# Three-layer graph network: gathered edge sums, weight products, row normalisation

A Trainium2 kernel in raw Bass, and a series of changes to it. Each change is traced through the code, then its result is given.

For each of three layers the Pool queue gathers source rows by indirect DMA into the ten slots of `raw`, using indices that the scalar queue copies into the two halves of `idx_ring`. The vector queue builds one-hot blocks in `oh`, and PE multiplies them with the rows into `sum_ps`, one window of 64 targets at a time. At a window's end the scalar and vector queues add the two halves into `agg`; PE transposes it and multiplies it by `W`, and the vector queue finishes the tile in `X`. Layers 0 and 2 normalise the tile; layer 1 applies Relu into the two-slot `hbuf`, which the sync queue stores to `rows32[1]` while it reloads `X`. Semaphores whose counts run on from layer to layer, such as `slot_full`, `slot_read`, `root_added` and `h_stored`, order the hand-overs in the layers.

## The inputs

The reference program's inputs, by name, type and shape:

~~~text
x: float32 [6250, 512]
src: int32 [100000]
dst: int32 [100000]
L0_gnn_t_emb: float32 [256]
L0_gnn_W: float32 [512, 512]
L0_gnn_b: float32 [512]
L0_gnn_Wt: float32 [256, 512]
L0_gnn_bt: float32 [512]
L1_gnn_Wl1: float32 [512, 512]
L1_gnn_Wr1: float32 [512, 512]
L1_gnn_b1: float32 [512]
L1_gnn_Wl2: float32 [512, 512]
L1_gnn_Wr2: float32 [512, 512]
L1_gnn_b2: float32 [512]
~~~

## The kernel

This version passes the check below. Parts that the changes do not touch are left out, as marked.

~~~python
import concourse.bass as bass
from concourse import mybir
from contextlib import ExitStack
def gnn_resnorm(nc, x, src, dst, t_emb, w0, b0, wt, bt, wl1t, wr1t, b1, wl2t, wr2t, b2, out):
    fp32, bf16 = mybir.dt.float32, mybir.dt.bfloat16
    i32, i16 = mybir.dt.int32, mybir.dt.int16
    ALU, ACT = mybir.AluOpType, mybir.ActivationFunctionType
    N, D = x.shape
    E = src.shape[0]
    P = 128
    T = -(-N // P)
    TAIL = N - (T - 1) * P
    KD = D // P
    KE = t_emb.shape[0] // P
    EPS = 1e-5
    H = P // 2
    WT = 2 * T
    WIN_BITS = 127
    assert WT + 1 <= WIN_BITS
    CH = 2
    GROUP = CH * P
    SLOTS = 10
    HR = 5
    REAL = -(-E // GROUP)
    NG = REAL + 1
    NBLK = REAL // SLOTS
    TAIL_GROUP = NBLK * SLOTS
    assert REAL == TAIL_GROUP + 1 and NBLK % 2 == 1
    NC = NG * CH
    QC = 7
    CQ = NC // QC
    NW = TAIL_GROUP // HR
    SB = -(-NG // P)
    PR = 2
    SORT_GAP = 6500
    HID = 2
    LAG = 3
    FIN_AT, DEV_AT, NORM_AT = 3, 4, 6
    NL = 3
    EC = -(-E // P)
    TWOS = [(t, min(2, T // 7 - t % (T // 7))) for t in range(T) if t % (T // 7) % 2 == 0]
    PAIRS = len(TWOS) // 7
    assert len(TWOS) == 7 * PAIRS
    HB = 34
    EPAD = NG * GROUP
    NB, BT = 7, T // 7
    assert EC % HB == 0 and NB * BT == T and EC // HB % 2 == 1
    assert CQ * QC == NC and CQ <= P and EPAD > P * EC
    ctx = ExitStack()
    with ctx:
        def sb(name, shape, dt, scope=ctx):
            return scope.enter_context(nc.sbuf_tensor(name, shape, dt))
        def pb(name, shape, dt):
            return ctx.enter_context(nc.psum_tensor(name, shape, dt))
        def sem(name):
            return ctx.enter_context(nc.semaphore(name))
        src_rows = nc.dram_tensor("src_rows", [NG, GROUP], i32, kind="Internal").ap()
        dst_rows = nc.dram_tensor("dst_rows", [NG, GROUP], i32, kind="Internal").ap()
        table0 = nc.dram_tensor("table0", [T * P, D], fp32, kind="Internal").ap()
        rows32 = [nc.dram_tensor(f"rows32_{n}", [(T + 3) * P, D], fp32, kind="Internal").ap() for n in range(1, NL)]
        tables = [table0] + rows32
        X = sb("X", [P, T, D], fp32)
        idx_tab = sb("idx_tab", [P, (NBLK + 1) * SLOTS * CH], fp32)
        dst_tab = sb("dst_tab", [P, NC], i16)
        dst_end = sb("dst_end", [P, CH], fp32)
        win_base = sb("win_base", [P, WT + 1], fp32)
        ended = sb("ended", [1, 1 + NG], i32)
        halves = sb("halves", [1, 2 + NW], i32)
        end_at = sb("end_at", [1, WT], i32)
        dst_rel = sb("dst_rel", [P, (NBLK + 1) * SLOTS * CH], bf16)
        rooted = sb("rooted", [1, 2 + NW], i32)
        b_all = sb("b_all", [P, D], fp32)
        ones = sb("ones", [P, P], fp32)
# ... lines 74 to 81 left out
        eps = sb("eps", [P, 1], fp32)
        unsorted = sb("unsorted", [1, 8], i32)
        idx_ring = sb("idx_ring", [P, 2 * SLOTS * CH], i32)
        early = ExitStack()
        dst_nat = sb("dst_nat", [P, EC], i32, early)
        dst_hi_i = sb("dst_hi_i", [P, EC], i32, early)
        dst_lo_i = sb("dst_lo_i", [P, EC], i32, early)
        dst_hi = sb("dst_hi", [P, EC], bf16, early)
        dst_lo = sb("dst_lo", [P, EC], bf16, early)
        iota_lo = sb("iota_lo", [P, P, HB], bf16, early)
        oh_lo = sb("oh_lo", [P, 2, P, HB], bf16, early)
        oh_hi = sb("oh_hi", [P, 2, T, HB], bf16, early)
        dst_next = sb("dst_next", [P, EC], i32, early)
        own_win_i = sb("own_win_i", [P, EC], i32, early)
        next_win_i = sb("next_win_i", [P, EC], i32, early)
        own_win = sb("own_win", [P, EC], bf16, early)
        next_win = sb("next_win", [P, EC], bf16, early)
        falls = sb("falls", [P, EC], bf16, early)
        fall_sum = sb("fall_sum", [P, 1], fp32, early)
        hpad = sb("hpad", [1, EPAD - E], i32, early)
        early.close()
        mid = ExitStack()
        dst_f = sb("dst_f", [P, NC], fp32, mid)
        ended_f = sb("ended_f", [P, SB * P], fp32, mid)
        assert 4 * (NC + SB * P) <= 4 * SLOTS * CH * H + 4 * CH * H
        stage = sb("stage", [P, 2, BT, D], fp32, mid)
        cnt = sb("cnt", [P, T], fp32, mid)
        n_w = sb("n_w", [P, T, 2], fp32, mid)
        end_w = sb("end_w", [P, WT], fp32, mid)
        grp_f = sb("grp_f", [P, 2, WT], fp32, mid)
        grp_i = sb("grp_i", [P, 2, WT], i32, mid)
        grp_s = sb("grp_s", [P, 2, WT], i32, mid)
        end_g = sb("end_g", [P, WT], fp32, mid)
        iota_w = sb("iota_w", [P, WT + 1], fp32, mid)
        iota_s = sb("iota_s", [P, SB], fp32, mid)
        pick = sb("pick", [P, SB + 2, WT], fp32, mid)
        ended_s = sb("ended_s", [P, SB], fp32, mid)
        ended_h = sb("ended_h", [P, 1], fp32, mid)
        ended_t = sb("ended_t", [P, 1], fp32, mid)
        rooted_w = sb("rooted_w", [P, 2], fp32, mid)
        half_last = sb("half_last", [P, 1], fp32, mid)
        src_nat = sb("src_nat", [P, QC, P], i32, mid)
        drow_nat = sb("drow_nat", [P, QC, P], i32, mid)
        src_f = sb("src_f", [P, QC, P], fp32, mid)
        drow_f = sb("drow_f", [P, QC, P], fp32, mid)
        late_wt = sb("late_wt", [P, KE, D], fp32, mid)
        tcol = sb("tcol", [P, KE, 2], fp32, mid)
        bin_row = sb("bin_row", [P, D], fp32, mid)
        mid.close()
        oh = sb("oh", [P, SLOTS, CH, H], fp32)
        oh_next = sb("oh_next", [P, CH, H], fp32)
        W = sb("W", [P, 2, KD, D], fp32)
        selfbuf = sb("selfbuf", [P, D], fp32)
        agg = sb("agg", [P, D], fp32)
        selfT = sb("selfT", [P, D], fp32)
        aggT = sb("aggT", [P, D], fp32)
        hbuf = sb("hbuf", [P, HID, D], fp32)
        junk = sb("junk", [P, D], fp32)
        half_sum = sb("half_sum", [H, D], fp32)
        sort = ExitStack()
        sort_gap = sb("sort_gap", [P, SORT_GAP], fp32, sort)
        sort_src = sb("sort_src", [P, EC], i32, sort)
        sort_dst = sb("sort_dst", [P, EC], i32, sort)
        sort_tile_i = sb("sort_tile_i", [P, EC], i32, sort)
        sort_tile = sb("sort_tile", [P, EC], fp32, sort)
        sort_skip = sb("sort_skip", [P, EC], fp32, sort)
# ... lines 148 to 151 left out
        place = sb("place", [P, 1], fp32, sort)
        place_i = sb("place_i", [P, 1], i32, sort)
        edge_val = sb("edge_val", [P, 2], i32, sort)
        sort.close()
        raw = sb("raw", [P, SLOTS, CH, D], fp32)
        sum_ps = pb("sum_ps", [P, D], fp32)
        aggT_ps = pb("aggT_ps", [P, D], fp32)
# ... lines 159 to 163 left out
        tmp_ps = [prod_ps[:, n * D:(n + 1) * D] for n in range(PR)] + [iota_ps, sum_ps[:, 0:D]]
        names = """edges_copied pad_made dst_loaded x_loaded consts_made oh_ready oh_used hist_done deg_made
            total_ps rows_loaded rows_cast src_ps dst_ps tabs_made loads_done bias_ps b0_made b0_all_ps bias_made x_biased ended_made
            staged_act staged_dve stage_stored0 stage_stored1 zero_stored wl_loaded wr_loaded chain oh_made
            self_loaded sum_ready half_taken agg_ready aggT_done aggT_ready prod_ready prod_read next_made next_used
            own_added selfT_done selfT_ready root_ready root_added root_taken
            mean_ready squares_made rstd_ready norm_ready x_stored h_stored h_ready x_reloaded idx_copied
            out_stored ended_ps ended_copied base_ps rel_made b_loaded end_copied b2_added slot_claimed x_tail_zero""".split()
        names += """order_read order_ps order_known sort_loaded sort_consts sort_oh_made sort_ranked sort_placed
            sort_counted sort_scattered sort_taken sort_read sort_made sort_done""".split()
        S = {n: sem(n) for n in names}
        slot_full = [sem(f"slot_full{n}") for n in range(SLOTS)]
        slot_read = [sem(f"slot_read{n}") for n in range(SLOTS)]
        block = ctx.enter_context(nc.Block())
        X2 = X[:, :, :].rearrange("p t d -> p (t d)")
        def tile_of_x(t1):
            return X2[:, bass.ds(t1 * D - D, D)]
        def fills(n, L):
            return L * (NBLK + (n == 0))
        def own_loads(L):
            return (0, 0, T + 2, 2 * T + 5)[L]
        def column(per_node, t1):
            return per_node[:, bass.ds(t1 - 1, 1)]
        def product(L, t1):
            return prod_ps[:, bass.ds(((t1 + T * L) % PR) * D, D)]
        def hidden(t1):
            return hbuf[:, :, :].rearrange("p b d -> p (b d)")[:, bass.ds((t1 % HID) * D, D)]
        def ended_before(which, g, groups):
            return nc.values_load_multi_w_load_instructions(
                ended[0:1, bass.ds(g, groups + 1)], engines=[which], min_val=0, max_val=WT,
                skip_runtime_bounds_check_because="a count of the windows, made by a sum of as many comparisons")[1]
        def halves_before(which, b):
            return nc.values_load_multi_w_load_instructions(
                halves[0:1, bass.ds(b * (SLOTS // HR), SLOTS // HR + 1)], engines=[which], min_val=0, max_val=WT,
                skip_runtime_bounds_check_because="a count of the windows, made by a sum of as many comparisons")[1]
        def last_half(which):
            return nc.values_load_multi_w_load_instructions(
                halves[0:1, NW:NW + 2], engines=[which], min_val=0, max_val=WT,
                skip_runtime_bounds_check_because="a count of the windows, made by a sum of as many comparisons")[1]
        def rooted_before(which, b):
            return nc.values_load_multi_w_load_instructions(
                rooted[0:1, bass.ds(b * (SLOTS // HR), SLOTS // HR + 1)], engines=[which], min_val=0, max_val=T + 1,
                skip_runtime_bounds_check_because="held between 0 and T + 1 when it is made")[1]
        def tile_at(w1, lag):
            return nc.s_assert_within(((w1 + 1) >> 1) - (lag + 1) // 2, 1, T, skip_runtime_bounds_check_because="the first windows are left out")
        def each(eng, first, end, part, most=WT):
            with eng.If(end > first):
                with eng.Fori(first & WIN_BITS, end) as w:
                    part(nc.s_assert_within(w + 1, 1, most, skip_runtime_bounds_check_because="a window or tile of the graph"))
                eng.nop()
        def load_columns(eng, buf, skip):
            for p0, p1 in ((0, P // 16 * 14), (P // 16 * 14, P - 1)):
                eng.dma_start(buf[p0:p1, :], dst[p0 * EC + skip:p1 * EC + skip].rearrange("(p c) -> p c", c=EC)
                              ).then_inc(S["dst_loaded"], 16)
            left = E - (P - 1) * EC - skip
            eng.dma_start(buf[P - 1:P, 0:left], dst[E - left:E].rearrange("(a c) -> a c", a=1)
                          ).then_inc(S["dst_loaded"], 16)
            eng.wait_ge(S["pad_made"], 1)
            eng.dma_start(buf[P - 1:P, left:EC], hpad[0:1, 0:EC - left]).then_inc(S["dst_loaded"], 16)
        @block.sync
        def _(sp):
# ... lines 225 to 268 left out
            def load_weights(n, w, done):
                sp.dma_start(W[:, n, :, :], w.rearrange("(k p) d -> p k d", p=P)).then_inc(S[done], 16)
            def load_bias(row):
                sp.dma_start(b_all[:, :], row.rearrange("(a d) -> a d", a=1).to_broadcast([P, D])
                             ).then_inc(S["b_loaded"], 16)
            load_bias(b1)
            stored = (S["stage_stored0"], S["stage_stored1"])
# ... lines 276 to 278 left out
                sp.wait_ge(S["staged_dve"], first + many - n - 1)
                sp.dma_start(table0[first * P:(first + many) * P, :].rearrange("(t p) d -> p t d", p=P),
                             stage[:, b % 2, k:k + many, :]).then_inc(stored[b % 2], 16)
            sp.wait_ge(S["tabs_made"], 2)
            sp.wait_ge(S["b0_made"], 1)
            sp.wait_ge(S["stage_stored0"], 16 * 4 * PAIRS)
            sp.wait_ge(S["stage_stored1"], 16 * 3 * PAIRS)
            load_weights(0, w0, "wl_loaded")
            load_weights(1, wr1t, "wr_loaded")
            with sp.Fori(0, T) as t:
                t1 = nc.s_assert_within(t + 1, 1, T, skip_runtime_bounds_check_because="a tile of the graph")
                sp.wait_ge(S["norm_ready"], t1)
                sp.dma_start(rows32[0][bass.ds(t1 * P - P, P), :], tile_of_x(t1)).then_inc(S["x_stored"], 16)
            load_weights(0, wl1t, "wl_loaded")
            sp.wait_ge(S["x_stored"], 16 * T)
            with sp.Fori(0, T) as t:
                t1 = nc.s_assert_within(t + 1, 1, T, skip_runtime_bounds_check_because="a tile of the graph")
                sp.wait_ge(S["h_ready"], t1)
                sp.wait_ge(S["h_stored"], t1 * 16 + 16 * (HID + LAG - 1))
                sp.dma_start(rows32[1][bass.ds(t1 * P - P, P), :], hidden(t1)).then_inc(S["h_stored"], 16)
                sp.dma_start(tile_of_x(t1), rows32[0][bass.ds(t1 * P - P, P), :]).then_inc(S["x_reloaded"], 16)
            load_weights(0, wl2t, "wl_loaded")
            with sp.Fori(0, T - 1) as t:
                t1 = nc.s_assert_within(t + 1, 1, T - 1, skip_runtime_bounds_check_because="not the last tile")
                sp.wait_ge(S["norm_ready"], t1 + T)
                sp.dma_start(out[bass.ds(t1 * P - P, P), :], tile_of_x(t1)).then_inc(S["out_stored"], 16)
            sp.wait_ge(S["norm_ready"], 2 * T)
            sp.dma_start(out[(T - 1) * P:N, :], X[0:TAIL, T - 1, :]).then_inc(S["out_stored"], 16)
            sp.wait_ge(S["out_stored"], 16 * T)
        @block.gpsimd
        def _(pool):
            nc.gpsimd.memset(hpad[0:1, :], -1).then_inc(S["pad_made"], 1)
            nc.gpsimd.memset(X[:, T - 1, :], 0.0).then_inc(S["x_tail_zero"], 1)
            nc.gpsimd.iota(iota_lo[:, :, :], [[1, P], [0, HB]], base=0, channel_multiplier=0,
                           allow_small_or_imprecise_dtypes=True)
            nc.gpsimd.memset(zeros[:, :], 0.0)
            nc.gpsimd.memset(ones[:, :], 1.0)
            nc.gpsimd.memset(ended[0:1, 0:1], 0)
            nc.gpsimd.memset(halves[0:1, 0:1], 0)
            nc.gpsimd.memset(dst_rel[:, NC:(NBLK + 1) * SLOTS * CH], -1.0)
            nc.gpsimd.memset(rooted[0:1, 0:1], 0)
            nc.gpsimd.memset(idx_tab[:, NC:(NBLK + 1) * SLOTS * CH], 0.0)
            nc.gpsimd.iota(win_base[:, :], [[H, WT + 1]], base=0, channel_multiplier=0,
                           allow_small_or_imprecise_dtypes=True)
# ... lines 323 to 330 left out
            nc.gpsimd.iota(iota_w[:, :], [[1, WT + 1]], base=0, channel_multiplier=0,
                           allow_small_or_imprecise_dtypes=True)
            nc.gpsimd.iota(iota_s[:, :], [[P, SB]], base=0, channel_multiplier=1,
                           allow_small_or_imprecise_dtypes=True).then_inc(S["consts_made"], 1)
            pool.wait_ge(S["order_known"], 1)
# ... lines 336 to 353 left out
            for L in range(NL):
# ... lines 355 to 359 left out
                else:
                    pool.wait_ge(S["h_stored"], 16 * (T + HID + LAG))
                def gather(blk, half, groups):
                    pool.wait_ge(S["idx_copied"], blk + ((NBLK + 1) * L + 1))
                    for n in range(groups):
                        pool.wait_ge(slot_read[n], blk + (fills(n, L) + 1))
                        pool.sem_inc(S["slot_claimed"], 1)
                        for j in range(CH):
                            at = (half * SLOTS + n) * CH + j
                            nc.gpsimd.indirect_dma_start(
                                out=raw[:, n, j, :], out_offset=None, in_=tables[L][:, :],
                                in_offset=bass.IndirectOffsetOnAxis(ap=idx_ring[:, at:at + 1], axis=0),
                            ).then_inc(slot_full[n], 16)
                with pool.Fori(0, NBLK - 1, 2) as blk:
                    gather(blk, 0, SLOTS)
# ... lines 375 to 378 left out
        def _(dve):
            v = nc.vector
            count = [0]
            def link(ins):
                count[0] += 1
                ins.then_inc(S["chain"], 1)
                dve.wait_ge(S["chain"], count[0])
# ... lines 386 to 405 left out
            def one_hots(b, half):
                dve.wait_ge(S["oh_used"], b + 1)
                lo_b = dst_lo[:, bass.ds(b * HB, HB)].unsqueeze(1).to_broadcast([P, P, HB])
                hi_b = dst_hi[:, bass.ds(b * HB, HB)].unsqueeze(1).to_broadcast([P, T, HB])
                v.tensor_tensor(oh_lo[:, half, :, :], iota_lo[:, :, :], lo_b, ALU.is_equal)
                v.tensor_tensor(oh_hi[:, half, :, :], iota_lo[:, 0:T, :], hi_b,
                                ALU.is_equal).then_inc(S["oh_ready"], 1)
# ... lines 413 to 485 left out
            def biases():
                dve.wait_ge(S["bias_ps"], 1)
                dve.wait_ge(S["consts_made"], 2)
                v.tensor_copy(bin_row[0:1, :], selfT_ps[0:1, :]).then_inc(S["b0_made"], 1)
            def tile_end_counts():
                dve.wait_ge(S["ended_ps"], 1)
                v.tensor_copy(ended[0:1, 1:1 + NG], hist_ps[0:1, 0:NG])
                v.tensor_copy(rooted[0:1, 1:2 + NW], aggT_ps[0:1, 0:1 + NW])
                v.tensor_copy(halves[0:1, 1:2 + NW], aggT_ps[0:1, P:P + 1 + NW])
                v.tensor_copy(ended_f[0:1, :], hist_ps[0:1, 0:SB * P]).then_inc(S["ended_copied"], 1)
            def column_numbers():
                dve.wait_ge(S["tabs_made"], 2)
                link(v.tensor_copy(iota_ps[:, 0:H], iota_row[:, 0:H]))
            def relative_targets():
                dve.wait_ge(S["tabs_made"], 2)
                dve.wait_ge(S["base_ps"], 1)
                link(v.tensor_copy(dst_tab[:, :], dst_f[:, :]))
                link(v.scalar_tensor_tensor(
                    dst_f[:, CH:NC].rearrange("p (g j) -> p g j", j=CH),
                    hist_ps[:, 0:NG - 1].unsqueeze(2).to_broadcast([P, NG - 1, CH]), -float(H),
                    dst_f[:, CH:NC].rearrange("p (g j) -> p g j", j=CH), ALU.mult, ALU.add))
                v.tensor_scalar(dst_rel[:, 0:NC], dst_f[:, :], -1.0, float(H), ALU.max,
                                ALU.min).then_inc(S["rel_made"], 1)
                dve.wait_ge(S["rel_made"], 1)
# ... lines 510 to 525 left out
            def own_rows(L, r):
                with dve.If(r > 1):
                    prev = nc.s_assert_within(r - 1, 1, T, skip_runtime_bounds_check_because="round 1 is left out")
                    dve.wait_ge(S["root_ready"], r + (T + 1) * (L - 1))
                    if L == 1:
                        v.tensor_tensor(tile_of_x(prev), root_ps[:, :], b_all[:, :],
                                        ALU.add).then_inc(S["root_added"], 1)
                    else:
                        v.tensor_tensor(tile_of_x(prev), b_all[:, :], tile_of_x(prev),
                                        ALU.add).then_inc(S["b2_added"], 1)
                        dve.wait_ge(S["b2_added"], prev)
                        v.tensor_tensor(tile_of_x(prev), root_ps[:, :], tile_of_x(prev),
                                        ALU.add).then_inc(S["root_added"], 1)
                dve.nop()
            def finish(L, t1):
                if L > 0:
                    dve.wait_ge(S["root_added"], t1 + (T * (L - 1) + 1 + LAG))
                else:
                    dve.wait_ge(S["x_biased"], t1 + LAG)
                dve.wait_ge(S["prod_ready"], t1 + (T * L + LAG))
                scale = column((dinv, rcnt, rcnt)[L], t1)
                if L == 1:
                    v.scalar_tensor_tensor(tile_of_x(t1), product(L, t1), scale, tile_of_x(t1), ALU.mult,
                                           ALU.add).then_inc(S["prod_read"], 1)
                    return
                v.scalar_tensor_tensor(tile_of_x(t1), product(L, t1), scale, tile_of_x(t1), ALU.mult, ALU.add,
                                       accum_out=column(sums, t1)).then_inc(S["prod_read"], 1)
                dve.wait_ge(S["prod_read"], t1 + (T * L + PR + LAG))
                v.tensor_scalar(column(sums, t1), column(sums, t1), -1.0 / D, None,
                                ALU.mult).then_inc(S["mean_ready"], 1)
            def add_halves(L, w1, h):
                if h == 0:
                    dve.wait_ge(S["aggT_done"], tile_at(w1, 0) + T * L)
                dve.wait_ge(S["half_taken"], w1 + WT * L)
                v.tensor_tensor(agg[h * H:(h + 1) * H, :], sum_ps[0:H, :], half_sum[:, :],
                                ALU.add).then_inc(S["agg_ready"], 1)
            def own_part(t1):
                dve.wait_ge(S["agg_ready"], t1 * 2)
                v.scalar_tensor_tensor(agg[:, :], tile_of_x(t1), column(dinv, t1), agg[:, :], ALU.mult,
                                       ALU.add).then_inc(S["own_added"], 1)
                dve.wait_ge(S["own_added"], t1)
                v.tensor_tensor(tile_of_x(t1), selfT_ps[:, :], tile_of_x(t1), ALU.add).then_inc(S["x_biased"], 1)
            def norm(L, t1):
                ends = L // 2 * T
                dve.wait_ge(S["root_taken"], t1 + (ends + LAG))
                v.reciprocal(column(root, t1), column(root, t1)).then_inc(S["rstd_ready"], 1)
                dve.wait_ge(S["rstd_ready"], t1 + (ends + LAG))
                v.tensor_scalar(tile_of_x(t1), tile_of_x(t1), column(sums, t1), column(root, t1), ALU.add,
                                ALU.mult).then_inc(S["norm_ready"], 1)
            for L in range(NL):
                def window_end(w1):
                    g = dve.value_load(end_at[0:1, bass.ds(w1 - 1, 1)], min_val=0, max_val=REAL - 1)
                    dve.wait_ge(S["next_used"], w1 + WT * L)
                    v.tensor_copy(dst_end[:, :], dst_tab[:, bass.ds(g * CH, CH)]).then_inc(S["end_copied"], 1)
                    dve.wait_ge(S["end_copied"], w1 + WT * L)
                    for j in range(CH):
                        made = v.tensor_scalar(oh_next[:, j, :], iota_row[:, 0:H], win_base[:, bass.ds(w1, 1)],
                                               dst_end[:, j:j + 1], ALU.add, ALU.is_equal)
                    made.then_inc(S["next_made"], 1)
                    with dve.If((w1 & 1) > 0):
                        add_halves(L, w1, 0)
                        with dve.If(w1 > FIN_AT):
                            finish(L, tile_at(w1, FIN_AT))
                        dve.nop()
                    with dve.Else():
                        add_halves(L, w1, 1)
                        if L == 0:
                            own_part(tile_at(w1, 0))
                        if L != 1:
                            with dve.If(w1 > NORM_AT):
                                norm(L, tile_at(w1, NORM_AT))
                            dve.nop()
                    dve.nop()
                def half_block(which, cols, read, times):
                    dve.wait_ge(read, times)
                    v.tensor_tensor(
                        oh[:, which * HR:(which + 1) * HR, :, :].rearrange("p n j e -> p (n j) e"),
                        iota_ps[:, 0:H].unsqueeze(1).to_broadcast([P, HR * CH, H]),
                        dst_rel[:, cols].unsqueeze(2).to_broadcast([P, HR * CH, H]),
                        ALU.is_equal).then_inc(S["oh_made"], 1)
                def groups(b):
                    ends = halves_before(mybir.EngineType.DVE, b)
                    if L > 0:
                        rounds = rooted_before(mybir.EngineType.DVE, b)
                    for half in range(2):
                        if L > 0:
                            each(dve, rounds[half], rounds[half + 1], lambda r: own_rows(L, r), T + 1)
                        each(dve, ends[half], ends[half + 1], window_end)
                        half_block(1 - half, bass.ds(b * (SLOTS * CH) + (half + 1) * HR * CH, HR * CH),
                                   slot_read[(SLOTS - 1, HR - 1)[half]], b + (fills(1, L) + half + 1))
                half_block(0, slice(0, HR * CH), slot_read[0], fills(0, L) + 1)
                if L == 0:
                    dve.wait_ge(S["b0_all_ps"], 1)
# ... lines 619 to 622 left out
                elif L == 2:
                    dve.wait_ge(S["x_reloaded"], 16 * T)
                if L > 0:
                    dve.wait_ge(S["b_loaded"], 16 * L)
                with dve.Fori(0, NBLK) as b:
                    groups(b)
                ends = last_half(mybir.EngineType.DVE)
# ... lines 630 to 640 left out
        def _(act):
# ... lines 642 to 653 left out
            def edge_tables():
                act.wait_ge(S["src_ps"], 1)
                a.activation(idx_tab[:, 0:4 * CQ], tmp_ps[0][:, 0:4 * CQ], ACT.Copy)
                a.activation(idx_tab[:, 4 * CQ:NC], tmp_ps[1][:, 0:NC - 4 * CQ], ACT.Copy).then_inc(S["tabs_made"], 1)
                act.wait_ge(S["dst_ps"], 1)
                a.activation(dst_f[:, 0:4 * CQ], tmp_ps[2][:, 0:4 * CQ], ACT.Copy)
                a.activation(dst_f[:, 4 * CQ:NC], tmp_ps[3][:, 0:NC - 4 * CQ], ACT.Copy).then_inc(S["tabs_made"], 1)
            for n, (first, many) in enumerate(TWOS):
                b = first // BT
# ... lines 663 to 669 left out
            def next_indices(to_half, of_block):
                a.activation(idx_ring[:, bass.ds(to_half * (SLOTS * CH), SLOTS * CH)],
                             idx_tab[:, bass.ds(of_block * (SLOTS * CH), SLOTS * CH)],
                             ACT.Copy).then_inc(S["idx_copied"], 1)
            for blk in range(2):
# ... lines 675 to 679 left out
            def take_transposed(L, t1):
                act.wait_ge(S["aggT_done"], t1 + (T * L + 1))
                a.activation(aggT[:, :], aggT_ps[:, :], ACT.Copy).then_inc(S["aggT_ready"], 1)
            def take_own(L):
                act.wait_ge(S["selfT_done"], (T + 2) * (L - 1) + 1)
                a.activation(selfT[:, :], selfT_ps[:, :], ACT.Copy).then_inc(S["selfT_ready"], 1)
            def window_end(L, w1):
                act.wait_ge(S["sum_ready"], w1 + WT * L)
                a.activation(half_sum[:, :], sum_ps[H:P, :], ACT.Copy).then_inc(S["half_taken"], 1)
                with act.If((w1 & 1) < 1):
                    take_transposed(L, tile_at(w1, 0))
                    with act.If(w1 > DEV_AT):
                        (deviation, rectify, deviation)[L](L, tile_at(w1, DEV_AT))
                    act.nop()
                act.nop()
            def own_rows(L, r):
                act.wait_ge(S["selfT_done"], r + ((T + 2) * (L - 1) + 1))
                a.activation(selfT[:, :], selfT_ps[:, :], ACT.Copy).then_inc(S["selfT_ready"], 1)
                act.dma_start(selfbuf[:, :], rows32[L - 1][bass.ds(r * P + P, P), :]).then_inc(S["self_loaded"], 16)
            def deviation(L, t1):
                ends = L // 2 * T
                act.wait_ge(S["mean_ready"], t1 + (ends + LAG))
                a.activation(junk[:, :], tile_of_x(t1), ACT.Square, bias=column(sums, t1),
                             accum_out=column(sqsum, t1)).then_inc(S["squares_made"], 1)
                act.wait_ge(S["squares_made"], t1 + (ends + LAG))
                a.activation(column(root, t1), column(sqsum, t1), ACT.Sqrt, scale=1.0 / D,
                             bias=eps[:, 0:1]).then_inc(S["root_taken"], 1)
            def rectify(L, t1):
                act.wait_ge(S["prod_read"], t1 + (T * L + PR + LAG))
                act.wait_ge(S["h_stored"], t1 * 16 + 16 * LAG)
                a.activation(hidden(t1), tile_of_x(t1), ACT.Relu).then_inc(S["h_ready"], 1)
            for L in range(NL):
                if L == 1:
                    act.wait_ge(S["x_stored"], 16 * T)
                elif L == 2:
                    act.wait_ge(S["h_stored"], 16 * (T + HID + LAG))
                if L > 0:
                    act.dma_start(selfbuf[:, :], rows32[L - 1][P:2 * P, :]).then_inc(S["self_loaded"], 16)
                def groups(b):
                    ends = halves_before(mybir.EngineType.Activation, b)
                    if L > 0:
                        rounds = rooted_before(mybir.EngineType.Activation, b)
                    for half in range(2):
                        if L > 0:
                            each(act, rounds[half], rounds[half + 1], lambda r: own_rows(L, r), T + 1)
                        each(act, ends[half], ends[half + 1], lambda w1: window_end(L, w1))
                    act.wait_ge(slot_read[SLOTS - 1], b + (fills(1, L) + 2))
                    next_indices(b % 2, (b + 2) % (NBLK + 1))
                with act.Fori(0, NBLK) as b:
                    groups(b)
                ends = last_half(mybir.EngineType.Activation)
                each(act, ends[0], ends[1], lambda w1: window_end(L, w1))
                act.wait_ge(slot_read[0], fills(0, L + 1) + 1)
                next_indices(NBLK % 2, 1)
                if L == 1:
                    act.wait_ge(S["root_ready"], T + 2)
                    act.dma_start(W[:, 1, :, :], wr2t.rearrange("(k p) d -> p k d", p=P)).then_inc(S["wr_loaded"], 16)
                    act.wait_ge(S["root_added"], T + 1 + LAG)
                    act.dma_start(b_all[:, :], b2.rearrange("(a d) -> a d", a=1).to_broadcast([P, D])
                                  ).then_inc(S["b_loaded"], 16)
                    act.wait_ge(S["h_stored"], 16 * (1 + HID + LAG))
                    act.wait_ge(S["self_loaded"], 16 * own_loads(2))
                    act.dma_start(selfbuf[:, :], rows32[1][0:P, :]).then_inc(S["self_loaded"], 16)
                    rectify(L, T - 1)
                    rectify(L, T)
                    take_own(2)
                else:
                    deviation(L, T - 1)
                    deviation(L, T)
                    if L == 0:
                        take_own(1)
            act.wait_ge(S["self_loaded"], 16 * own_loads(3))
        @block.tensor
        def _(pe):
            mm = nc.tensor.matmul
            def clear(bank, cols):
                return mm(bank[:, 0:cols], zeros[:, :], zeros[:, 0:1].to_broadcast([P, cols]), start=True, stop=False,
                          skip_group_check=True)
            pe.sem_inc(S["oh_used"], 2)
            pe.sem_inc(S["aggT_done"], 1)
            pe.sem_inc(S["root_ready"], 1)
            for n in range(SLOTS):
                pe.sem_inc(slot_read[n], 1)
            pe.sem_inc(S["next_used"], 1)
            pe.sem_inc(S["prod_ready"], LAG)
            pe.wait_ge(S["consts_made"], 2)
            pe.wait_ge(S["order_read"], 1)
            mm(aggT_ps[0:1, 0:1], fall_sum[:, :], ones[:, 0:1], start=True, stop=True).then_inc(S["order_ps"], 1)
            clear(hist_ps, T)
            def count(b, half):
                pe.wait_ge(S["oh_ready"], b + 1)
                for c in range(HB):
                    last = mm(hist_ps[:, 0:T], oh_lo[:, half, :, c], oh_hi[:, half, :, c], start=False, stop=False,
                              skip_group_check=True)
                last.then_inc(S["oh_used"], 1)
# ... lines 775 to 806 left out
            pe.wait_ge(S["ended_copied"], 1)
            mm(hist_ps[:, 0:SB * P], ones[0:1, :], ended_f[0:1, :], start=True, stop=True).then_inc(S["base_ps"], 1)
            pe.wait_ge(S["rows_cast"], 1)
            for rows, banks, done in ((src_f, tmp_ps[0:2], "src_ps"), (drow_f, tmp_ps[2:4], "dst_ps")):
# ... lines 811 to 815 left out
            def window_end(L, n, w1):
                win = w1 + WT * L
                mm(sum_ps[:, 0:1], zeros[:, :], zeros[:, 0:1], start=False, stop=True,
                   skip_group_check=True).then_inc(S["sum_ready"], 1)
                with pe.If((w1 & 1) > 0):
                    with pe.If(w1 > 2):
                        weigh(L, tile_at(w1, 2), 0)
                    pe.nop()
                    add_next(n, win)
                with pe.Else():
                    with pe.If(w1 > 2):
                        weigh(L, tile_at(w1, 2), 1)
                    pe.nop()
                    add_next(n, win)
                    transpose_sum(L, tile_at(w1, 0))
                pe.nop()
            def add_next(n, win):
                pe.wait_ge(S["next_made"], win)
                pe.wait_ge(S["agg_ready"], win)
                add_rows(oh_next, n, True).then_inc(S["next_used"], 1)
            def transpose_sum(L, t1):
                if L == 0:
                    pe.wait_ge(S["own_added"], t1)
                for k in range(KD):
                    last = nc.tensor.transpose(aggT_ps[:, k * P:(k + 1) * P], agg[:, k * P:(k + 1) * P], ident[:, :])
                last.then_inc(S["aggT_done"], 1)
            def weigh(L, t1, half):
                if half == 0:
                    pe.wait_ge(S["wl_loaded"], 16 * (L + 1))
                    pe.wait_ge(S["prod_read"], t1 + (T * L + LAG))
                    pe.wait_ge(S["aggT_ready"], t1 + (T * L + LAG))
                for k in range(half * KD // 2, (half + 1) * KD // 2):
                    last = mm(product(L, t1), aggT[:, k * P:(k + 1) * P], W[:, 0, k, :], start=(k == 0),
                              stop=(k == KD - 1))
                if half == 1:
                    last.then_inc(S["prod_ready"], 1)
            def add_rows(of, n, fresh):
                for j in range(CH):
                    last = mm(sum_ps[j * H:(j + 1) * H, :], of[:, j, :], raw[:, n, j, :], start=fresh, stop=False,
                              skip_group_check=True)
                return last
            def by_weights(out_ps, xT, n, done):
                for k in range(KD):
                    last = mm(out_ps, xT[:, k * P:(k + 1) * P], W[:, n, k, :], start=(k == 0),
                              stop=(k == KD - 1))
                last.then_inc(done, 1)
            def own_rows(L, r):
                pe.wait_ge(S["root_added"], r + (T * (L - 1) + LAG))
                pe.wait_ge(S["selfT_ready"], r + (T + 2) * (L - 1))
                by_weights(root_ps[:, :], selfT, 1, S["root_ready"])
                pe.wait_ge(S["self_loaded"], (r + (own_loads(L) + L - 1)) * 16)
                transpose_own(selfbuf)
            def transpose_own(rows):
                for k in range(KD):
                    last = nc.tensor.transpose(selfT_ps[:, k * P:(k + 1) * P], rows[:, k * P:(k + 1) * P],
                                               ident[:, :])
                last.then_inc(S["selfT_done"], 1)
            clear(sum_ps, D)
            for L in range(NL):
                if L == 0:
                    pe.wait_ge(S["b0_made"], 1)
                else:
                    pe.wait_ge(S["wr_loaded"], 16 * L)
                    if L == 1:
                        pe.wait_ge(S["x_biased"], T + LAG)
                        pe.wait_ge(S["norm_ready"], 1)
                        transpose_own(X[:, 0, :])
# ... lines 883 to 885 left out
                def groups(b):
                    ends = ended_before(mybir.EngineType.PE, b * SLOTS, SLOTS)
                    if L > 0:
                        rounds = rooted_before(mybir.EngineType.PE, b)
                    for n in range(SLOTS):
                        if L > 0 and n % HR == 0:
                            each(pe, rounds[n // HR], rounds[n // HR + 1], lambda r: own_rows(L, r), T + 1)
                        group(b, n, ends[n], ends[n + 1])
                def group(b, n, first, end):
                    if n % HR == 0:
                        pe.wait_ge(S["oh_made"], b * (SLOTS // HR) + ((NW + 1) * L + n // HR + 1))
                    pe.wait_ge(slot_full[n], b * (16 * CH) + 16 * CH * (fills(n, L) + 1))
                    with pe.If(end > first):
                        add_rows(oh[:, n, :, :], n, False)
# ... lines 900 to 902 left out
                        mm(sum_ps[:, 0:1], zeros[:, :], zeros[:, 0:1], start=False, stop=False,
                           skip_group_check=True).then_inc(slot_read[n], 1)
                    with pe.Else():
                        add_rows(oh[:, n, :, :], n, False).then_inc(slot_read[n], 1)
                    pe.nop()
                with pe.Fori(0, NBLK) as b:
# ... lines 909 to 913 left out
_INS = ['x', 'src', 'dst', 'L0_gnn_t_emb', 'L0_gnn_W', 'L0_gnn_b', 'L0_gnn_Wt', 'L0_gnn_bt', 'L1_gnn_Wl1', 'L1_gnn_Wr1',
        'L1_gnn_b1', 'L1_gnn_Wl2', 'L1_gnn_Wr2', 'L1_gnn_b2']
_TRANSPOSED = ('L1_gnn_Wl1', 'L1_gnn_Wr1', 'L1_gnn_Wl2', 'L1_gnn_Wr2')
def build(nc, arrays):
    args = [nc.dram_tensor(f"in_{n}", arrays[f"in_{n}"].shape, mybir.dt.from_np(arrays[f"in_{n}"].dtype),
                           kind="ExternalInput").ap() for n in _INS]
    out = nc.dram_tensor("out_0", arrays["in_x"].shape, mybir.dt.float32, kind="ExternalOutput").ap()
    gnn_resnorm(nc, *args, out)
def kernel(**inputs):
    import numpy as np
    import concourse.bacc as bacc
    from concourse.bass_utils import run_bass_kernel_spmd
    nc = bacc.Bacc("TRN2", target_bir_lowering=False, num_devices=1)
    arrays = {}
    for n in _INS:
        w = np.asarray(inputs[n])
        arrays[f"in_{n}"] = np.ascontiguousarray(w.T if n in _TRANSPOSED else w)
    build(nc, arrays)
    return run_bass_kernel_spmd(nc, [arrays], core_ids=[0]).results[0]["out_0"]
~~~

## The check

Each version is built for the chip and then run in the instruction-level simulator with its race detector on. The run must end, and the outputs must be finite and agree with the reference within bounds. A version can fail by a data race (a PSUM bank conflict among them), a semaphore race, a deadlock, NaN or inf, wrong values, a read of memory that it has not written, or a refusal by the build. The simulator fills memory that was never written with NaN and refuses most reads of bytes that still belong to an earlier tile.

## Change 1, to the kernel above

~~~diff
--- before.py
+++ after.py
@@ -294,7 +294,6 @@
             with sp.Fori(0, T) as t:
                 t1 = nc.s_assert_within(t + 1, 1, T, skip_runtime_bounds_check_because="a tile of the graph")
                 sp.wait_ge(S["h_ready"], t1)
-                sp.wait_ge(S["h_stored"], t1 * 16 + 16 * (HID + LAG - 1))
                 sp.dma_start(rows32[1][bass.ds(t1 * P - P, P), :], hidden(t1)).then_inc(S["h_stored"], 16)
                 sp.dma_start(tile_of_x(t1), rows32[0][bass.ds(t1 * P - P, P), :]).then_inc(S["x_reloaded"], 16)
             load_weights(0, wl2t, "wl_loaded")
~~~

The change removes the sync queue's wait on `h_stored` before each store of `hidden(t1)` to `rows32[1]`. Two things are to be checked: whether the count at which ACT loads `rows32[1][0:P, :]` into `selfbuf` proves that the first tile's store has landed, and whether the count `rectify` awaits proves that the store reading the same `hbuf` slot has finished.

Layer 2 awaits `16 * (T + HID + LAG)` after T stores, so `h_stored` counts up from 16 * 5. The load of `rows32[1][0:P, :]` awaits `16 * (1 + HID + LAG)` = 16 * 6, one store above that start. A DMA's sixteen increments come from engines that finish independently. With the stores of tiles 1 and 2 both in flight, ten increments of one and six of the other reach 16 * 6, so the count does not prove that tile 1 has landed.

The same count is awaited earlier on the scalar queue. `rectify` awaits 16 * (t1 + 3), which for tile 3 is 16 * 6, before it writes `hidden(3)`, slot 3 % 2 = 1. The store of tile 1 reads that slot. `rectify` of tile 2 has already raised `h_ready` to 2, and the sync queue now goes from the store of tile 1 to that of tile 2 on `h_ready` alone. Either store's increments can meet the wait, so the Relu can overwrite a slot that is still being read. This wait precedes the end-of-layer load and is the first to break.

Verdict: it fails with a semaphore race.

Result: the version failed with a semaphore race.

~~~text
SemaphoreRace: Activation (I-7680) waits for semaphore $152 h_stored >= 96, which can be met by SP (I-251) (incremented it to 96) and also by SP (I-251) (incremented it to 112): on hardware the wait may pass after either.
~~~

## Change 2, to the kernel above

~~~diff
--- before.py
+++ after.py
@@ -712,7 +712,7 @@
                 if L == 1:
                     act.wait_ge(S["x_stored"], 16 * T)
                 elif L == 2:
-                    act.wait_ge(S["h_stored"], 16 * (T + HID + LAG))
+                    act.wait_ge(S["h_stored"], 16 * (T + HID))
                 if L > 0:
                     act.dma_start(selfbuf[:, :], rows32[L - 1][P:2 * P, :]).then_inc(S["self_loaded"], 16)
                 def groups(b):
@@ -734,10 +734,10 @@
                 if L == 1:
                     act.wait_ge(S["root_ready"], T + 2)
                     act.dma_start(W[:, 1, :, :], wr2t.rearrange("(k p) d -> p k d", p=P)).then_inc(S["wr_loaded"], 16)
-                    act.wait_ge(S["root_added"], T + 1 + LAG)
+                    act.wait_ge(S["root_added"], T + 1)
                     act.dma_start(b_all[:, :], b2.rearrange("(a d) -> a d", a=1).to_broadcast([P, D])
                                   ).then_inc(S["b_loaded"], 16)
-                    act.wait_ge(S["h_stored"], 16 * (1 + HID + LAG))
+                    act.wait_ge(S["h_stored"], 16 * (1 + HID))
                     act.wait_ge(S["self_loaded"], 16 * own_loads(2))
                     act.dma_start(selfbuf[:, :], rows32[1][0:P, :]).then_inc(S["self_loaded"], 16)
                     rectify(L, T - 1)
~~~

The change drops `LAG` from three waits of the scalar queue, two on `h_stored` and one on `root_added`. Two things are to be checked: whether the last layer-1 read of `b_all` in `own_rows` is ordered before the DMA that writes `b2` there, and whether every tile of `rows32[1]` has been stored before the scalar queue loads it into `selfbuf`.

PE's round 1 awaits `root_added` at 1 + `LAG` = 4 before any add, so that count starts at 4. In layer 1 the vector rounds 2 to T + 1 each read `b_all` and add 1, ending at T + 4. PE's round T + 1 awaits T + 1 + `LAG` = T + 4 before `by_weights` raises `root_ready`, preset to 1, to T + 2. The scalar queue still awaits that T + 2 first, so the last read of `b_all` precedes the `b2` load.

`h_stored` starts at 16 * 5, and the sync queue waits out each store before the next. `rectify`, on the loading queue, awaits 16 * (t1 + 3): tile 3 proves store 1, and tile T proves store T - 2, before layer 2 begins. Tiles T - 1 and T load in rounds T - 3 and T - 2, behind layer 2 adds that follow `x_reloaded` at 16 * T. The Trainium skill ("DMA: Bandwidth & Descriptors") says that an engine's increment lands after its earlier writes; store T and the reload after it both use sixteen engines. Every tile is stored in time.

Verdict: it passes the check.

Result: the version passed the check.

## Change 3, to the kernel above

~~~diff
--- before.py
+++ after.py
@@ -723,7 +723,7 @@
                         if L > 0:
                             each(act, rounds[half], rounds[half + 1], lambda r: own_rows(L, r), T + 1)
                         each(act, ends[half], ends[half + 1], lambda w1: window_end(L, w1))
-                    act.wait_ge(slot_read[SLOTS - 1], b + (fills(1, L) + 2))
+                    act.wait_ge(slot_full[SLOTS - 1], b * (16 * CH) + 16 * CH * (fills(SLOTS - 1, L) + 1))
                     next_indices(b % 2, (b + 2) % (NBLK + 1))
                 with act.Fori(0, NBLK) as b:
                     groups(b)
~~~

The change makes the scalar queue wait on `slot_full[SLOTS - 1]` instead of `slot_read[SLOTS - 1]` before `next_indices` rewrites a half of `idx_ring`. Two things are to be checked: whether the new threshold is reached only once block `b`'s gathers into the last slot are complete, and whether the gathers into all other slots have finished reading that half of `idx_ring` by then.

Each block runs `CH` = 2 gathers into slot 9, each adding 16 to `slot_full[9]`, so block b of layer L brings it to 32 * (L * NBLK + b + 1). The new threshold is exactly that, because `fills(SLOTS - 1, L)` is L * NBLK. The next gather into slot 9 waits on `slot_read[9]` for PE's read of block b, and PE reads only after awaiting this same `slot_full[9]` count. No later gather can contribute, so the wait passes only when both of block b's gathers are complete.

`next_indices(b % 2, ...)` rewrites the 20 columns that block b's twenty gathers use, and `gather` issues slots 0 to 9 in order. The Trainium skill ("DMA: Bandwidth & Descriptors") says that a pair of Q7 cores computes a Pool DMA's descriptors, which carry the addresses. A gather's source addresses come from its `idx_ring` column, and each Q7 core takes instructions in strict order. The columns of slots 0 to 8 have therefore been read before slot 9's descriptors exist, and the rewrite meets no reader.

Verdict: it passes the check.

Result: the version passed the check.

## Change 4, to the kernel above

~~~diff
--- before.py
+++ after.py
@@ -573,6 +573,10 @@
                 v.tensor_scalar(tile_of_x(t1), tile_of_x(t1), column(sums, t1), column(root, t1), ALU.add,
                                 ALU.mult).then_inc(S["norm_ready"], 1)
             for L in range(NL):
+                if L == 2:
+                    dve.wait_ge(S["x_reloaded"], 16 * T)
+                if L > 0:
+                    dve.wait_ge(S["b_loaded"], 16 * L)
                 def window_end(w1):
                     g = dve.value_load(end_at[0:1, bass.ds(w1 - 1, 1)], min_val=0, max_val=REAL - 1)
                     dve.wait_ge(S["next_used"], w1 + WT * L)
~~~

The change adds vector-queue waits at the top of the layer loop, on `x_reloaded` for layer 2 and on `b_loaded` for layers 1 and 2, ahead of the layer's first `half_block`. Two things are to be checked: whether all `T` reloads behind `x_reloaded` can finish using only vector work already issued, and whether the load signalling `b_loaded` needs no `oh_made` or `root_added` from behind the wait.

In layer 2 the code already awaits `x_reloaded` and `b_loaded` before its `groups` loop, so only `half_block(0, ...)` moves behind the waits. A reload follows `h_ready`, raised by layer 1's `rectify`, which awaits `prod_read` up to 2 * T + 5, counted by layer 1's `finish`. Each layer makes 1 + 2 * NBLK = NW + 1 increments of `oh_made`, and PE's layer 1 groups stay within 2 * (NW + 1). The moved block supplies the next one, which PE first awaits in layer 2's group 0. All T reloads finish without it.

For layer 1, `b_loaded` at 16 comes from `load_bias(b1)`, which the sync queue issues before the `table0` stores that feed layer 0. For layer 2 the second 16 comes from the `b2` load, which the scalar queue issues within its layer 1 body, after `root_ready` at T + 2 and `root_added` at T + 1 + `LAG`. Those counts come from rounds of `own_rows(1, r)`; `own_rows(2, r)` runs inside `groups`, after both waits. Neither load needs anything from behind the wait, so every queue proceeds.

Verdict: it passes the check.

Result: the version passed the check.
